# A change to a kernel

A Trainium2 kernel in raw Bass. Each change is traced through the code before it is run; then its result is given, and at the end why.

## The inputs

From the reference program:

~~~python
kernel_name = 'mk_conv_preact_d1_conv_nchw256_61aab5'
_drawn_inputs = setup_inputs
def setup_inputs(seed: int = 0):
    np.random.seed(seed)
    _w = jnp.asarray
    def _rec_inputs():
        import jax
        import jax.numpy as jnp
        _gk = jax.random.key(seed)
        x = -0.0002928 + 1 * jax.random.normal(jax.random.fold_in(_gk, 1), (4, 256, 64, 64), jnp.float32)
        return x
    x = _rec_inputs()
    def _L0_conv_setup():
        import jax, jax.numpy as jnp
        import numpy as np
        B, C, H, W = (4, 256, 64, 64)
        CQ = C // 4
        key = jax.random.key(seed)
        k1, k2, k3, k4, k5 = jax.random.split(key, 5)
        x = jax.random.normal(k1, (B, C, H, W), dtype=jnp.float32)
        Wq = jax.random.normal(k2, (CQ, C), dtype=jnp.float32) * (1.0 / np.sqrt(C))
        Wk = jax.random.normal(k3, (CQ, C), dtype=jnp.float32) * (1.0 / np.sqrt(C))
        Wv = jax.random.normal(k4, (C, C), dtype=jnp.float32) * (1.0 / np.sqrt(C))
        gamma = jax.random.normal(k5, (1,), dtype=jnp.float32)
        return {'x': x, 'Wq': Wq, 'Wk': Wk, 'Wv': Wv, 'gamma': gamma}
    _L0_conv_all = _L0_conv_setup()
    _L0_conv_in = {k: v for k, v in _L0_conv_all.items() if k in ('Wq', 'Wk', 'Wv', 'gamma', )}
    del _L0_conv_all
    return {
        "x": x,
        "L0_conv_Wq": _L0_conv_in["Wq"],
        "L0_conv_Wk": _L0_conv_in["Wk"],
        "L0_conv_Wv": _L0_conv_in["Wv"],
        "L0_conv_gamma": _L0_conv_in["gamma"],
    }
def setup_inputs(seed=0):
    import zlib
    import numpy as np
    out = dict(_drawn_inputs(seed))
    spreads = {}
    factors = {}
    for name, (base, spread) in spreads.items():
        noise = np.random.default_rng([zlib.crc32(name.encode()), seed]).standard_normal(out[name].shape)
        drawn = base * np.exp(spread * noise) if base else spread * noise
        out[name] = jnp.asarray(drawn.astype(out[name].dtype))
    for name, factor in factors.items():
        out[name] = (out[name] * factor).astype(out[name].dtype)
    return out
~~~

## The kernel

This version passes the check below. Parts that the changes do not touch are left out, as marked.

~~~python
import concourse.bass as bass
from concourse import mybir
from contextlib import ExitStack
def groupnorm_attention(nc, x, wqT, wkT, wvT, gamma, out):
    f32, f16, i32 = mybir.dt.float32, mybir.dt.float16, mybir.dt.int32
    ALU, ACT, AX = mybir.AluOpType, mybir.ActivationFunctionType, mybir.AxisListType
    BATCH, C, N = x.shape
    P = 128
    H = C // P
    CQ = wqT.shape[1]
    M = 256
    CPB = N // M
    K = BATCH * CPB
    T = N // P
    GT = 4
    G = T // GT
    GW = GT * M
    MB2 = M // P
    RING = 4
    FGW = 512
# ... lines 21 to 28 stand in the diff
    NQ = P // QP
    NB = M // QP
    CONSTS = 3 + 1 + 2 * NQ - 1
    EPS = 1e-5
    SHIFT = 8.0
    RSQRT_GUESS = 0x5F3759DF
    COEF = 22
    COEF_VAR = 10
# ... lines 37 to 51 stand in the diff
        def sb(name, shape, dt):
            return ctx.enter_context(nc.sbuf_tensor(name, shape, dt))
# ... lines 54 to 74 stand in the diff
        OT = sb("OT", [P, H, MB2, NQ, QP], f32)
        ATT = sb("ATT", [P, H, MB2, NQ, QP], f32)
# ... lines 77 to 84 stand in the diff
        alike = sb("alike", [P, P], f32)
        rden = sb("rden", [P, MB2], f32)
        stats = sb("stats", [P, H, NPC * 2, 6], f32)
        mv = sb("mv", [P, H, 2], f32)
        cm = sb("cm", [P, 32], f32)
        cv = sb("cv", [P, 32], f32)
        tm = sb("tm", [P, NG, GN], f32)
        tv = sb("tv", [P, NG, GN], f32)
        gmean = sb("gmean", [P, NG], f32)
        gvar = sb("gvar", [P, NG], f32)
        gr = sb("gr", [P, NG], f32)
        gt = sb("gt", [P, NG], f32)
        bm = sb("bm", [P, NG, GN], f32)
        br = sb("br", [P, NG, GN], f32)
        nmean = sb("nmean", [P, 32], f32)
# ... lines 100 to 108 stand in the diff
        x0_in = [sem(f"x0_in{i}") for i in range(NPC)]
        xin_in = sem("xin_in")
        xres_in = sem("xres_in")
        out_stored = [sem("out_stored0"), sem("out_stored1")]
        consts = sem("consts")
        places = sem("places")
        w_split = sem("w_split")
        w_hi = sem("w_hi")
        xin_read = sem("xin_read")
        x0_measured = sem("x0_measured")
        coef_step = sem("coef_step")
        coefs_ready = sem("coefs_ready")
        res_coefs = sem("res_coefs")
        xn_ready = sem("xn_ready")
        xh_ready = sem("xh_ready")
        xl_ready = [sem("xl_ready0"), sem("xl_ready1")]
# ... lines 125 to 136 stand in the diff
        mx_shared = sem("mx_shared")
        mxc_ready = sem("mxc_ready")
        mb_ready = sem("mb_ready")
        sub_ready = sem("sub_ready")
        exp_done = sem("exp_done")
        pl_ready = sem("pl_ready")
        weighed = sem("weighed")
        rden_ready = sem("rden_ready")
        osb_ready = sem("osb_ready")
        ot_ready = sem("ot_ready")
        osb_turned = sem("osb_turned")
        att_in = [sem(f"att_in{i}") for i in range(NQ)]
        res_ready = sem("res_ready")
        out_ready = sem("out_ready")
        last_ready = sem("last_ready")
        block = ctx.enter_context(nc.Block())
        def sc(s):
            k, g = divmod(s, G)
            first = (k % 2) * T * M + g * GW
# ... lines 156 to 172 stand in the diff
            for q in range(NPC):
# ... lines 174 to 179 stand in the diff
                b, j = divmod(k, CPB)
                sp.dma_start(xres[:, :, :], xv[b, :, :, j * M:(j + 1) * M]).then_inc(xres_in, 16)
            def store(k):
                b, j = divmod(k, CPB)
                if k == K - 1:
                    sp.wait_ge(last_ready, 1)
                else:
                    sp.wait_ge(out_ready, k + 1)
                sp.dma_start(ov[b, :, :, j * M:(j + 1) * M], RES[:, k % 2, :, :]).then_inc(out_stored[k % 2], 16)
            def regroup(k):
                sp.wait_ge(osb_turned, k + 1)
                if k > 0:
                    sp.wait_ge(out_ready, k)
                for q in range(NQ):
                    for i in range(NQ):
                        sp.dma_start(ATT[q * QP:(q + 1) * QP, :, :, i, :],
# ... lines 196 to 202 stand in the diff
                    regroup(k - 1)
                    store(k - 1)
                if k + 1 < K:
                    sp.wait_ge(res_ready, k + 1)
                    residual_input(k + 1)
                if b + 1 < BATCH:
                    p = j - STAT_FIRST + 1
                    if 0 <= p < NPC:
                        if p > 0:
                            sp.wait_ge(xin_read, b * NPC + p)
                        elif b > 0:
                            sp.wait_ge(xl_ready[1], NPC * (b + 1))
                            sp.wait_ge(xl_ready[0], NPC * (b + 1))
                        load(b + 1, p)
                    p = j - NORM_FIRST + 1
                    if j == STAT_FIRST + NPC - 1:
                        sp.wait_ge(xin_read, (b + 1) * NPC)
                        load(b + 1, 0)
# ... lines 221 to 226 stand in the diff
        @block.gpsimd
        def _(pool):
            pool.memset(V[:, :].rearrange("p (t w) -> p t w", w=VW)[:, :, C:C + 1], 1.0).then_inc(consts, 1)
            pool.memset(ident[:, :], 0.0).then_inc(consts, 1)
            pool.wait_ge(consts, 2)
            pool.affine_select(out=ident[:, :], in_=ident[:, :], compare_op=ALU.not_equal, fill=1.0,
                               base=0, pattern=[[-1, P]], channel_multiplier=1).then_inc(consts, 1)
            pool.memset(alike[:, :], 0.0).then_inc(consts, 1)
            for i, shift in enumerate(range(QP - P, P, QP)):
                pool.wait_ge(consts, 4 + i)
                pool.affine_select(out=alike[:, :], in_=alike[:, :], compare_op=ALU.not_equal, fill=1.0,
                                   base=shift, pattern=[[-1, P]], channel_multiplier=1).then_inc(consts, 1)
            for q in range(NPC):
                pool.wait_ge(xh_ready, 2 * q + 2)
                pool.tensor_tensor(XL[:, 1, piece(q)], x0[:, 1, piece(q)], XH[:, 1, piece(q)],
                                   ALU.subtract).then_inc(xl_ready[1], 1)
            def low_weights(s):
                pool.wait_ge(exp_done, s + 1)
                pool.tensor_tensor(PL[:, s % RING, :], sc(s), PH[:, s % RING, :], ALU.subtract).then_inc(pl_ready, 1)
            def residual(k):
                b = k // CPB
# ... lines 248 to 251 left out
                for h in range(H):
                    r = pool.tensor_scalar(RES[:, k % 2, h, :], xres[:, h, :], rscale[:, b % 2, h:h + 1],
                                           rbias[:, b % 2, h:h + 1], ALU.mult, ALU.add)
                r.then_inc(res_ready, 1)
            def add_attention(k):
                for q in range(NQ):
                    pool.wait_ge(att_in[q], 16 * NQ * (k + 1))
                pool.wait_ge(res_ready, k + 1)
                flat = "p h m q n -> p (h m q n)"
                r = RES[:, k % 2, :, :].rearrange("p h n -> p (h n)")
                pool.tensor_tensor(r, r, ATT[:, :, :, :, :].rearrange(flat), ALU.add).then_inc(out_ready, 1)
            def low_input(b, p):
                for h in range(H):
                    pool.wait_ge(xh_ready, 2 * (NPC * b + p) + h + 1)
                    pool.tensor_tensor(XL[:, h, piece(p)], xin[:, h, :], XH[:, h, piece(p)],
                                       ALU.subtract).then_inc(xl_ready[h], 1)
            for s in range(EXP_LEAD):
                low_weights(s)
            for n in range(K * G):
                k, g = divmod(n, G)
                b, j = divmod(k, CPB)
                if n + EXP_LEAD < K * G:
                    low_weights(n + EXP_LEAD)
                if g == 4:
                    residual(k)
                if g == 5 and k > 0:
                    add_attention(k - 1)
                if g == 6 and b + 1 < BATCH and NORM_FIRST <= j < NORM_FIRST + NPC:
                    low_input(b + 1, j - NORM_FIRST)
        @block.tensor
        def _(pe):
            mm = nc.tensor.matmul
            def project_fg(u, o):
                b, i = divmod(u, NFG)
# ... lines 286 to 301 stand in the diff
                        mm(o, xh, wvl[:, h, :], start=False, stop=False)
                        m = mm(o, xl, wvh[:, h, :], start=False, stop=h == H - 1)
                m.then_inc(v_ready, 1)
# ... lines 305 to 405 stand in the diff
                    act.wait_ge(weighed, s - RING + 1)
# ... lines 407 to 455 stand in the diff
                    for h in range(H):
                        nc.scalar.copy(XH[:, h, piece(p)], xin[:, h, :]).then_inc(xh_ready, 1)
        @block.vector
        def _(dve):
            ve = nc.vector
            def stepper(n, before):
                done = [before]
                def step(ins):
                    done[0] += 1
                    ins.then_inc(coef_step, 1)
                    dve.wait_ge(coef_step, n * COEF + done[0])
                return step, done
            def group_variances(n):
# ... lines 469 to 477 left out
                step(ve.tensor_reduce(gmean[:, :], tm[:, :, :], axis=AX.X, op=ALU.add))
# ... lines 479 to 481 left out
                step(ve.tensor_tensor(tm[:, :, :], tm[:, :, :], spread, ALU.subtract))
                step(ve.tensor_tensor(tm[:, :, :], tm[:, :, :], tm[:, :, :], ALU.mult))
                step(ve.tensor_tensor(tv[:, :, :], tv[:, :, :], tm[:, :, :], ALU.add))
                step(ve.tensor_reduce(gvar[:, :], tv[:, :, :], axis=AX.X, op=ALU.add))
                step(ve.tensor_scalar(gvar[:, :], gvar[:, :], 1.0 / GN, EPS, ALU.mult, ALU.add))
                assert done[0] == COEF_VAR
            def inverse_roots(n):
# ... lines 489 to 492 left out
                step(ve.tensor_scalar(gr[:, :].bitcast(i32), gt[:, :].bitcast(i32), -1.0, float(RSQRT_GUESS),
                                      ALU.mult, ALU.add))
                for _ in range(3):
                    step(ve.scalar_tensor_tensor(gt[:, :], gr[:, :], -0.5, gr[:, :], ALU.mult, ALU.mult))
                    step(ve.tensor_tensor(gt[:, :], gt[:, :], gvar[:, :], ALU.mult))
                    step(ve.scalar_tensor_tensor(gr[:, :], gt[:, :], 1.5, gr[:, :], ALU.add, ALU.mult))
                ve.transpose(nmean[:, :], bm[:, :, :].rearrange(flat))
                step(ve.tensor_copy(br[:, :, :], gr[:, :].unsqueeze(2).to_broadcast([P, NG, GN])))
                assert done[0] == COEF
                ve.transpose(nrstd[:, :], br[:, :, :].rearrange(flat)).then_inc(coefs_ready, 1)
                dve.wait_ge(coefs_ready, n + 1)
                ve.tensor_scalar(rscale[:, n % 2, :], nrstd[:, 0:H], 1.0, None, ALU.add)
                ve.scalar_tensor_tensor(rbias[:, n % 2, :], nmean[:, 0:H], -1.0, nrstd[:, 0:H],
# ... lines 506 to 532 stand in the diff
                    dve.wait_ge(places, 2)
                else:
# ... lines 535 to 545 stand in the diff
                if c > 0:
                    dve.wait_ge(sub_ready, c * G)
                ve.transpose(MB[:, 0:M], mxc[:, :].unsqueeze(2).to_broadcast([P, NB, QP])).then_inc(mb_ready, 1)
# ... lines 549 to 578 stand in the diff
                if k > 0:
                    for q in range(NQ):
                        dve.wait_ge(att_in[q], 16 * NQ * k)
                ve.transpose(OT[:, :, :, :, :].rearrange("p h m q n -> p h m (q n)"),
                             OSB[:, :, :].rearrange("p m (h c) -> p h m c", h=H)).then_inc(osb_turned, 1)
# ... lines 584 to 590 stand in the diff
            for i in range(NQ):
                last = ve.memset(place[i * QP:(i + 1) * QP, i, :], 1.0)
            last.then_inc(places, 1)
            ve.memset(cm[:, :], 0.0)
            ve.memset(cv[:, :], 1.0)
            for q in range(NPC):
                dve.wait_ge(x0_in[q], 16)
                for a in range(2 * q, 2 * q + 2):
                    for h in range(H):
                        last = ve.bn_stats(stats[:, h, a, :], x0[:, h, a * 512:(a + 1) * 512])
            last.then_inc(x0_measured, 1)
            dve.wait_ge(x0_measured, 1)
            group_variances(0)
            inverse_roots(0)
            for q in range(NPC + 1):
                if q < NPC:
                    for h in range(H):
                        last = normalise(x0[:, h, piece(q)], h)
                    last.then_inc(xn_ready, 1)
                if q > 0:
                    dve.wait_ge(xh_ready, 2 * q)
                    ve.tensor_tensor(XL[:, 0, piece(q - 1)], x0[:, 0, piece(q - 1)], XH[:, 0, piece(q - 1)],
                                     ALU.subtract).then_inc(xl_ready[0], 1)
                if q == 0:
# ... lines 615 to 666 stand in the diff
                        dve.wait_ge(xin_in, 16 * (2 * NPC * b + p + 1))
                        for a in range(2):
                            for h in range(H):
                                last = ve.bn_stats(stats[:, h, 2 * p + a, :], xin[:, h, a * 512:(a + 1) * 512])
                        last.then_inc(xin_read, 1)
                    if j == VARS_AT:
                        dve.wait_ge(xin_read, (b + 1) * NPC)
                        group_variances(b + 1)
                    if j == ROOTS_AT:
                        inverse_roots(b + 1)
                    if NORM_FIRST <= j < NORM_FIRST + NPC:
                        p = j - NORM_FIRST
                        dve.wait_ge(xin_in, 16 * (2 * NPC * b + NPC + p + 1))
# ... lines 680 to 682 left out
            divide(K - 1)
            scale_output(K - 1)
            add_residual(K - 1)
def kernel(**inputs):
# ... lines 687 to 692 left out
    arrays = {
        "x": x.reshape(b, c, hh * ww),
        "wqT": np.ascontiguousarray(np.transpose(inputs["L0_conv_Wq"])),
# ... lines 696 to 700 left out
    args = [nc.dram_tensor(n, a.shape, f32, kind="ExternalInput").ap() for n, a in arrays.items()]
# ... lines 702 to 705 left out
~~~

## The check

Each version is built for the chip and then run in the instruction-level simulator with its race detector on. The run must end, and the outputs must be finite and agree with the reference within bounds. A version can fail by a data race, a semaphore race, a deadlock, NaN or inf, wrong values, a read of memory that it has not written, or a refusal by the build. The simulator fills memory that was never written with NaN and refuses most reads of bytes that still belong to an earlier tile. The race detector takes semaphore waits and drains, with what follows from them, as order. Queue order serves between TensorE's matmuls and transposes, except in the row-tile case below; on another engine it does not order a compute instruction's write after an earlier compute instruction's read, whatever the distance. It also counts as data races, when nothing orders them, two engines on one PSUM bank and 32-partition quadrant, reads included; two matmuls from different row tiles of one tiling mode into one bank and quadrant; and two Pool instructions in which different Q7 cores both read or both write the same 16 partitions, the cores being counted from each operand's start partition. A wait on an engine's compute instruction covers its earlier compute instructions. Most reads of SBUF or PSUM bytes last written under another tensor's name are refused, padding included.

## Change 1, to the kernel above

~~~diff
--- before.py
+++ after.py
@@ -21,8 +21,8 @@
     NFG = N // FGW
     NPC = 4
     PC = N // NPC
-    VW = C + 2 + C
-    VL0 = C + 2
+    VW = 528
+    VL0 = 264
     GN = 8
     NG = 32 // GN
     QP = 32
@@ -37,15 +37,21 @@
     SUB_LEAD = 4
     EXP_LEAD = 3
     FG_FIRST = CPB - 3
-    V_FIRST = CPB - 1
+    OB = 3
     STAT_FIRST = 1
     VARS_AT = 5
     ROOTS_AT = 6
     NORM_FIRST = 7
     assert 2 * CQ == P and C == H * P and G == NFG == 8 and MB2 == 2 and CPB == 16
-    FG_AT = {(FG_FIRST, 3 + i): i for i in range(5)} | {(FG_FIRST + 1, 3 + i): 5 + i for i in range(3)}
-    V_AT = {(V_FIRST, 3 + i): i for i in range(4)}
-    V_LATE = {(0, 3 + i): 4 + i for i in range(4)}
+    MID, END = 0, 1
+    FG_AT = {place: i for i, place in enumerate(
+        [(FG_FIRST, g, END) for g in (0, 1, 3, 4, 5, 6)] + [(FG_FIRST + 1, g, END) for g in (0, 1)])}
+    V_AT = {place: i for i, place in enumerate(
+        [(CPB - 1, 0, END)] + [(CPB - 1, g, e) for g in (1, 3, 4, 5, 6) for e in (MID, END)])}
+    V_LATE = {place: len(V_AT) + i for i, place in enumerate(
+        [(0, 0, END), (0, 1, MID), (0, 1, END), (0, 3, MID), (0, 3, END)])}
+    NV = 2 * G
+    assert len(FG_AT) == NFG and len(V_AT) + len(V_LATE) == NV
     xv = x.rearrange("b (h p) n -> b p h n", p=P)
     ov = out.rearrange("b (h p) n -> b p h n", p=P)
     with ExitStack() as ctx:
@@ -54,21 +60,21 @@
         def sem(name):
             return ctx.enter_context(nc.semaphore(name))
         F1 = sb("F1", [P, N], f16)
-        G1 = sb("G1", [P, N], f16)
-        GL = sb("GL", [P, N], f16)
+        GG = sb("GG", [P, 2, N], f16)
+        G1, GL = GG[:, 0, :], GG[:, 1, :]
         V = sb("V", [P, T * VW], f16)
         XH = sb("XH", [P, H, N], f16)
         XL = sb("XL", [P, H, N], f16)
-        wqk = sb("wqk", [P, H, P], f32)
-        wv = sb("wv", [P, H, C], f32)
-        wqkh = sb("wqkh", [P, H, P], f16)
-        wqkl = sb("wqkl", [P, H, P], f16)
+        wqkh = sb("wqkh", [P, H, P + CQ], f16)
+        wqkl = sb("wqkl", [P, H, P + CQ], f16)
         wvh = sb("wvh", [P, H, C], f16)
         wvl = sb("wvl", [P, H, C], f16)
         gam = sb("gam", [P, 1], f32)
         ident = sb("ident", [P, P], f32)
         SC = sb("SC", [P, 2 * T * M], f32)
         x0 = SC[:, T * M:2 * T * M].rearrange("p (h n) -> p h n", h=H)
+        wqk = SC[:, 0:H * (P + CQ)].rearrange("p (h q) -> p h q", h=H)
+        wv = SC[:, H * (P + CQ):H * (P + CQ + C)].rearrange("p (h v) -> p h v", h=H)
         PH = sb("PH", [P, RING, GW], f16)
         PL = sb("PL", [P, RING, GW], f16)
         OSB = sb("OSB", [P, MB2, C], f32)
@@ -77,8 +83,9 @@
         RES = sb("RES", [P, 2, H, M], f32)
         xin = sb("xin", [P, H, PC], f32)
         xres = sb("xres", [P, H, M], f32)
-        MX = sb("MX", [P, 2 * M], f32)
-        MT = sb("MT", [P, 2 * M], f32)
+        XM = sb("XM", [P, GW], f32)
+        MX = sb("MX", [P, M], f32)
+        MT = sb("MT", [P, M], f32)
         mxs = sb("mxs", [P, NQ, NB], f32)
         mxc = sb("mxc", [P, NB], f32)
         place = sb("place", [P, NQ, NB], f32)
@@ -100,9 +107,8 @@
         nrstd = sb("nrstd", [P, 32], f32)
         rscale = sb("rscale", [P, 2, H], f32)
         rbias = sb("rbias", [P, 2, H], f32)
-        O = ctx.enter_context(nc.psum_tensor("O", [P, 2, MB2, 512], f32))
-        S = ctx.enter_context(nc.psum_tensor("S", [P, GW], f32))
-        XM = ctx.enter_context(nc.psum_tensor("XM", [P, 512], f32))
+        O = ctx.enter_context(nc.psum_tensor("O", [P, OB, 512], f32))
+        S = ctx.enter_context(nc.psum_tensor("S", [P, 2, GW], f32))
         MB = ctx.enter_context(nc.psum_tensor("MB", [P, 512], f32))
         mxq = MB[:, M:M + NB]
         w_in = sem("w_in")
@@ -125,12 +131,14 @@
         fg_ready = sem("fg_ready")
         fg_hi = sem("fg_hi")
         fg_done = sem("fg_done")
+        g_in = [sem(f"g_in{i}") for i in range(NFG)]
         v_ready = sem("v_ready")
         v_hi = sem("v_hi")
         v_done = sem("v_done")
         s_ready = sem("s_ready")
         s_stored = sem("s_stored")
         s_maxed = sem("s_maxed")
+        mx_ready = sem("mx_ready")
         mx_turned = sem("mx_turned")
         mxq_ready = sem("mxq_ready")
         mxs_ready = sem("mxs_ready")
@@ -156,17 +164,24 @@
             return SC[:, first:first + GW]
         def piece(p):
             return slice(p * PC, (p + 1) * PC)
-        def late_values(k, g):
+        def halves(u):
+            top, bottom = slice(0, CQ), slice(CQ, P)
+            return (bottom, top) if u % 2 else (top, bottom)
+        def bank(k, m):
+            return O[:, (MB2 * k + m) % OB, :]
+        def spare(k):
+            return O[:, (MB2 * k + 2) % OB, :]
+        def next_v(k, g, at):
             b, j = divmod(k, CPB)
-            if (j, g) in V_AT and b + 1 < BATCH:
-                return (b + 1) * G + V_AT[j, g]
-            if (j, g) in V_LATE and b > 0:
-                return b * G + V_LATE[j, g]
+            if (j, g, at) in V_AT and b + 1 < BATCH:
+                return (b + 1) * NV + V_AT[j, g, at]
+            if (j, g, at) in V_LATE and b > 0:
+                return b * NV + V_LATE[j, g, at]
             return None
-        def next_fg(k, g):
+        def next_fg(k, g, at):
             b, j = divmod(k, CPB)
-            if (j, g) in FG_AT and b + 1 < BATCH:
-                return (b + 1) * NFG + FG_AT[j, g]
+            if (j, g, at) in FG_AT and b + 1 < BATCH:
+                return (b + 1) * NFG + FG_AT[j, g, at]
             return None
         @block.sync
         def _(sp):
@@ -174,6 +189,7 @@
                 sp.dma_start(x0[:, :, piece(q)], xv[0, :, :, piece(q)]).then_inc(x0_in[q], 16)
             sp.dma_start(wqk[:, :, 0:CQ], wqT.rearrange("(h p) q -> p h q", p=P)).then_inc(w_in, 16)
             sp.dma_start(wqk[:, :, CQ:P], wkT.rearrange("(h p) q -> p h q", p=P)).then_inc(w_in, 16)
+            sp.dma_start(wqk[:, :, P:P + CQ], wqT.rearrange("(h p) q -> p h q", p=P)).then_inc(w_in, 16)
             sp.dma_start(wv[:, :, :], wvT.rearrange("(h p) v -> p h v", p=P)).then_inc(w_in, 16)
             sp.dma_start(gam[:, :], gamma).then_inc(w_in, 16)
             def residual_input(k):
@@ -196,7 +212,14 @@
                                      OT[i * QP:(i + 1) * QP, :, :, q, :]).then_inc(att_in[q], 16)
             def load(b, p):
                 sp.dma_start(xin[:, :, :], xv[b, :, :, piece(p)]).then_inc(xin_in, 16)
+            def double_g(u):
+                f, g = halves(u)
+                n = slice(u % NFG * FGW, (u % NFG + 1) * FGW)
+                sp.wait_ge(fg_done, u + 1)
+                sp.dma_start(GG[f, :, n], GG[g, :, n]).then_inc(g_in[u % NFG], 16)
             residual_input(0)
+            for u in range(NFG):
+                double_g(u)
             for k in range(K):
                 b, j = divmod(k, CPB)
                 if k > 0:
@@ -221,6 +244,9 @@
                     elif 0 < p < NPC:
                         sp.wait_ge(xl_ready[1], NPC * (b + 1) + p)
                         load(b + 1, p)
+                    for place, i in FG_AT.items():
+                        if place[0] == j:
+                            double_g((b + 1) * NFG + i)
             store(K - 1)
             for parity in range(2):
                 sp.wait_ge(out_stored[parity], 16 * K // 2)
@@ -286,16 +312,16 @@
                 for h in range(H):
                     pe.wait_ge(xl_ready[h], b * NPC + i // 2 + 1)
                 n = slice(i * FGW, (i + 1) * FGW)
+                w = slice(i % 2 * CQ, i % 2 * CQ + P)
                 for h in range(H):
-                    mm(o, wqkh[:, h, :], XH[:, h, n], start=h == 0, stop=False)
-                    mm(o, wqkl[:, h, :], XH[:, h, n], start=False, stop=False)
-                    m = mm(o, wqkh[:, h, :], XL[:, h, n], start=False, stop=h == H - 1)
+                    mm(o, wqkh[:, h, w], XH[:, h, n], start=h == 0, stop=False)
+                    mm(o, wqkl[:, h, w], XH[:, h, n], start=False, stop=False)
+                    m = mm(o, wqkh[:, h, w], XL[:, h, n], start=False, stop=h == H - 1)
                 m.then_inc(fg_ready, 1)
-            def project_v(u, pair):
-                g = u % G
-                for i in range(GT):
-                    t = g * GT + i
-                    o = O[:, pair, i // 2, (i % 2) * C:(i % 2 + 1) * C]
+            def project_v(u, bank):
+                for i in range(2):
+                    t = u % NV * 2 + i
+                    o = bank[:, i * C:(i + 1) * C]
                     for h in range(H):
                         xh, xl = XH[:, h, t * P:(t + 1) * P], XL[:, h, t * P:(t + 1) * P]
                         mm(o, xh, wvh[:, h, :], start=h == 0, stop=False)
@@ -305,101 +331,130 @@
             def scores(q):
                 k, g = divmod(q, G)
                 cols = slice((k % CPB) * M, (k % CPB + 1) * M)
-                if q > 0:
-                    pe.wait_ge(s_stored, q)
-                for i in range(GT):
-                    f = F1[:, (g * GT + i) * P:(g * GT + i + 1) * P]
-                    mm(S[:, i * M:(i + 1) * M], f, G1[:, cols], start=True, stop=False)
-                    m = mm(S[:, i * M:(i + 1) * M], f, GL[:, cols], start=False, stop=True)
-                m.then_inc(s_ready, 1)
-            def weigh(n):
+                def rows(a, i):
+                    t = (g + a) * GT + i
+                    return slice(t * P, (t + 1) * P)
+                def to(a, i):
+                    return S[:, a, i * M:(i + 1) * M]
+                for a in range(2):
+                    if q > 0:
+                        pe.wait_ge(s_maxed, q)
+                        pe.wait_ge(s_stored, q - 1 + a)
+                    for i in (0, 2):
+                        mm(to(a, i), F1[:, rows(a, i)], G1[:, cols], start=True, stop=False)
+                for i in (0, 2, 1, 3):
+                    for a, half in enumerate((slice(0, CQ), slice(CQ, P))):
+                        mm(to(a, i), F1[half, rows(a, i)], GL[half, cols], start=i % 2 == 1, stop=i % 2 == 0)
+                for a in range(2):
+                    for i in (1, 3):
+                        m = mm(to(a, i), F1[:, rows(a, i)], G1[:, cols], start=False, stop=True)
+                    m.then_inc(s_ready, 1)
+            def weigh(n, m):
                 k, g = divmod(n, G)
-                pe.wait_ge(pl_ready, n + 1)
+                o = bank(k, m)
                 for i in range(GT):
                     t = g * GT + i
                     vh = V[:, t * VW:t * VW + C + 1]
                     vl = V[:, t * VW + VL0:t * VW + VL0 + C]
-                    for m in range(MB2):
-                        o = O[:, k % 2, m, :]
-                        cols = slice(i * M + m * P, i * M + (m + 1) * P)
-                        mm(o[:, 0:C + 1], PH[:, n % RING, cols], vh, start=t == 0, stop=False)
-                        mm(o[:, 0:C], PH[:, n % RING, cols], vl, start=False, stop=False)
-                        w = mm(o[:, 0:C + 1], PL[:, n % RING, cols], vh, start=False, stop=t == T - 1)
-                w.then_inc(weighed, 1)
-            def share_maxima(c, bank):
+                    cols = slice(i * M + m * P, i * M + (m + 1) * P)
+                    mm(o[:, 0:C + 1], PH[:, n % RING, cols], vh, start=t == 0, stop=False)
+                    mm(o[:, 0:C], PH[:, n % RING, cols], vl, start=False, stop=False)
+                    w = mm(o[:, 0:C + 1], PL[:, n % RING, cols], vh, start=False, stop=t == T - 1)
+                if m == MB2 - 1:
+                    w.then_inc(weighed, 1)
+            def share_maxima(c, o):
                 pe.wait_ge(mxs_ready, c + 1)
-                mm(bank[:, 0:NQ * NB], alike[:, :], mxs[:, :, :].rearrange("p i j -> p (i j)"),
+                mm(o[:, 0:NQ * NB], alike[:, :], mxs[:, :, :].rearrange("p i j -> p (i j)"),
                    start=True, stop=True).then_inc(mx_shared, 1)
             def turn_output(k):
                 pe.wait_ge(osb_ready, MB2 * (k + 1))
                 for h in range(H):
                     for m in range(MB2):
-                        r = nc.tensor.transpose(O[:, k % 2, 0, h * M + m * P:h * M + (m + 1) * P],
+                        r = nc.tensor.transpose(spare(k)[:, h * M + m * P:h * M + (m + 1) * P],
                                                 OSB[:, m, h * P:(h + 1) * P], ident[:, :])
                 r.then_inc(ot_ready, 1)
             pe.wait_ge(consts, CONSTS)
             pe.wait_ge(w_split, 2)
-            for i in range(NFG + 3):
-                if i < NFG:
-                    if i >= 4:
-                        pe.wait_ge(fg_done, i - 3)
-                    project_fg(i, O[:, i // 2 % 2, i % 2, :])
-                if i >= 3:
-                    pe.wait_ge(fg_done, i - 2)
-                    scores(i - 3)
-            for g in range(G):
-                scores(G + g)
-                if g == 1:
-                    share_maxima(0, O[:, 0, 1, :])
-                    pe.wait_ge(mxc_ready, 1)
-                if g >= 2:
-                    pe.wait_ge(v_done, g - 1 if g < G - 1 else g)
-                project_v(g, (g + 1) % 2 if g < G - 1 else 1)
+            for i in range(NFG):
+                if i >= OB:
+                    pe.wait_ge(fg_done, i - OB + 1)
+                project_fg(i, O[:, i % OB, :])
+                if i % 2 == 1 and i >= 3:
+                    pe.wait_ge(fg_done, i - 1)
+                    if i == 3:
+                        pe.wait_ge(g_in[0], 16)
+                    scores((i // 2 - 1) * 2)
+            pe.wait_ge(fg_done, NFG)
+            scores(G - 2)
+            for u in range(NV):
+                if u >= 2:
+                    pe.wait_ge(v_done, u - 1)
+                project_v(u, O[:, u % 2, :])
+                if u % 2 == 1 and u < G:
+                    scores(G + u - 1)
+                if u == 8:
+                    share_maxima(0, O[:, 2, :])
+            def extra(k, g, at):
+                u = next_fg(k, g, at)
+                if u is not None:
+                    pe.wait_ge(osb_ready, MB2 * k)
+                    pe.wait_ge(mxc_ready, k + (2 if g > 2 else 1))
+                    pe.wait_ge(fg_done, u)
+                    project_fg(u, spare(k))
+                u = next_v(k, g, at)
+                if u is not None:
+                    pe.wait_ge(osb_ready, MB2 * k)
+                    pe.wait_ge(mxc_ready, k + (2 if g > 2 else 1))
+                    pe.wait_ge(v_done, u)
+                    project_v(u, spare(k))
             for n in range(K * G):
                 k, g = divmod(n, G)
-                b = k // CPB
-                if k + 2 < K:
+                b, j = divmod(k, CPB)
+                if g % 2 == 0 and k + 2 < K:
                     nb, i = divmod(k + 2, CPB)
                     if i == 0:
-                        pe.wait_ge(fg_done, nb * NFG + g + 1)
+                        pe.wait_ge(fg_done, nb * NFG + g + 2)
+                    if g == 0 and i % 2 == 0 and k + 2 > 2:
+                        pe.wait_ge(g_in[i // 2], 16 * (nb + 1))
                     scores(n + 2 * G)
-                if g == 2 and k == 0:
-                    pe.wait_ge(v_done, G)
-                u = next_fg(k, g)
-                if u is not None:
+                pe.wait_ge(pl_ready, n + 1)
+                if g == 0:
+                    pe.wait_ge(mxc_ready, k + 1)
+                    if j == FG_FIRST + 1 and b + 1 < BATCH:
+                        pe.wait_ge(fg_done, (b + 1) * NFG + 6)
+                    if j == FG_FIRST + 2 and b + 1 < BATCH:
+                        pe.wait_ge(fg_done, (b + 2) * NFG)
+                if j == 0:
+                    pe.wait_ge(v_done, b * NV + 2 * g + 2 if b else NV)
+                if g == 0 and j == 1:
+                    pe.wait_ge(v_done, (b + 1) * NV)
+                weigh(n, 0)
+                extra(k, g, MID)
+                if g == 2 and k + 1 < K:
                     pe.wait_ge(osb_ready, MB2 * k)
-                    pe.wait_ge(mxc_ready, k + 2)
-                    pe.wait_ge(fg_done, u - 1)
-                    project_fg(u, O[:, (k + 1) % 2, u % 2, :])
-                u = late_values(k, g)
-                if u is not None:
-                    pe.wait_ge(osb_ready, MB2 * k)
-                    pe.wait_ge(mxc_ready, k + 2)
-                    pe.wait_ge(v_done, u)
-                    project_v(u, (k + 1) % 2)
-                if g == 0:
-                    if k >= 2:
-                        pe.wait_ge(osb_ready, MB2 * (k - 1))
-                    pe.wait_ge(mxc_ready, k + 1)
-                    if k % CPB in (FG_FIRST + 1, FG_FIRST + 2):
-                        pe.wait_ge(fg_done, min(b + 1, BATCH - 1) * NFG + (5 if k % CPB == FG_FIRST + 1 else 8))
-                if g == 0 and k % CPB == 0:
-                    pe.wait_ge(v_done, b * G + len(V_AT) if b else G - 1)
-                if g == 0 and k % CPB == 1:
-                    pe.wait_ge(v_done, (b + 1) * G)
-                if b > 0 and k % CPB == 0 and g >= len(V_AT):
-                    pe.wait_ge(v_done, b * G + g + 1)
-                weigh(n)
-                if g == 2 and k + 1 < K:
-                    share_maxima(k + 1, O[:, (k + 1) % 2, 1, :])
+                    if j == FG_FIRST and b + 1 < BATCH:
+                        pe.wait_ge(fg_done, (b + 1) * NFG + 2)
+                    if j == FG_FIRST + 1 and b + 1 < BATCH:
+                        pe.wait_ge(fg_done, (b + 2) * NFG)
+                    if j == CPB - 1:
+                        pe.wait_ge(v_done, (b + 1) * NV + 3)
+                    if j == 0 and b > 0:
+                        pe.wait_ge(v_done, b * NV + len(V_AT) + 3)
+                    share_maxima(k + 1, spare(k))
+                if g == 0 and k > 0:
+                    pe.wait_ge(osb_ready, MB2 * (k - 1) + 1)
+                weigh(n, 1)
+                extra(k, g, END)
             turn_output(K - 1)
         @block.scalar
         def _(act):
             def store(q):
                 act.wait_ge(s_ready, q + 1)
+                if q % 2 == 1:
+                    act.wait_ge(s_maxed, q)
                 if q >= 2 * G:
                     act.wait_ge(pl_ready, q - 2 * G + 1)
-                nc.scalar.activation(sc(q), S[:, :], ACT.Copy).then_inc(s_stored, 1)
+                nc.scalar.activation(sc(q), S[:, q % 2, :], ACT.Copy).then_inc(s_stored, 1)
             def exps(s):
                 act.wait_ge(sub_ready, s + 1)
                 if s >= RING:
@@ -407,49 +462,57 @@
                 nc.scalar.activation(PH[:, s % RING, :], sc(s), ACT.Exp, bias=SHIFT)
                 nc.scalar.activation(sc(s), sc(s), ACT.Exp, bias=SHIFT).then_inc(exp_done, 1)
             def round_fg(u, o):
+                f, g = halves(u)
                 n = slice(u % NFG * FGW, (u % NFG + 1) * FGW)
                 act.wait_ge(fg_ready, u + 1)
-                nc.scalar.copy(F1[0:CQ, n], o[0:CQ, :])
-                nc.scalar.copy(G1[CQ:P, n], o[CQ:P, :])
-                nc.scalar.copy(G1[0:CQ, n], o[CQ:P, :]).then_inc(fg_hi, 1)
-            def round_v(u, pair):
-                first = u % G * GT * VW
-                vh = V[:, first:first + GT * VW].rearrange("p (t w) -> p t w", w=VW)[:, :, 0:C]
+                nc.scalar.copy(F1[f, n], o[f, :])
+                nc.scalar.copy(G1[g, n], o[g, :]).then_inc(fg_hi, 1)
+            def round_v(u, o):
+                first = u % NV * 2 * VW
+                vh = V[:, first:first + 2 * VW].rearrange("p (t w) -> p t w", w=VW)[:, :, 0:C]
                 act.wait_ge(v_ready, u + 1)
-                nc.scalar.copy(vh, O[:, pair, :, :].rearrange("p m (t c) -> p (m t) c", c=C)).then_inc(v_hi, 1)
-            act.wait_ge(w_in, 64)
+                nc.scalar.copy(vh, o.rearrange("p (t c) -> p t c", c=C)).then_inc(v_hi, 1)
+            def extra(k, g, at):
+                u = next_fg(k, g, at)
+                if u is not None:
+                    round_fg(u, spare(k))
+                u = next_v(k, g, at)
+                if u is not None:
+                    round_v(u, spare(k))
+            act.wait_ge(w_in, 80)
             nc.scalar.copy(wqkh[:, :, :], wqk[:, :, :])
             nc.scalar.copy(wvh[:, :, :], wv[:, :, :]).then_inc(w_hi, 1)
             for q in range(NPC):
                 act.wait_ge(xn_ready, q + 1)
                 for h in range(H):
                     nc.scalar.copy(XH[:, h, piece(q)], x0[:, h, piece(q)]).then_inc(xh_ready, 1)
-            for i in range(NFG + 3):
-                if i < NFG:
-                    round_fg(i, O[:, i // 2 % 2, i % 2, :])
-                if i >= 3:
+            for i in range(NFG):
+                round_fg(i, O[:, i % OB, :])
+                if i % 2 == 1 and i >= 3:
+                    if i == 3:
+                        for h in range(H):
+                            act.wait_ge(xl_ready[h], NPC)
                     store(i - 3)
-            for g in range(G):
-                if g == 0:
-                    for h in range(H):
-                        act.wait_ge(xl_ready[h], NPC)
-                store(G + g)
-                round_v(g, (g + 1) % 2 if g < G - 1 else 1)
-                if g >= G - EXP_LEAD:
-                    exps(g - G + EXP_LEAD)
+                    store(i - 2)
+            store(G - 2)
+            store(G - 1)
+            for u in range(NV):
+                round_v(u, O[:, u % 2, :])
+                if u % 2 == 1 and u < G:
+                    store(G + u - 1)
+                    store(G + u)
+            for s in range(EXP_LEAD):
+                exps(s)
             for n in range(K * G):
                 k, g = divmod(n, G)
                 b, j = divmod(k, CPB)
-                if k + 2 < K:
-                    store(n + 2 * G)
-                u = next_fg(k, g)
-                if u is not None:
-                    round_fg(u, O[:, (k + 1) % 2, u % 2, :])
-                u = late_values(k, g)
-                if u is not None:
-                    round_v(u, (k + 1) % 2)
                 if n + EXP_LEAD < K * G:
                     exps(n + EXP_LEAD)
+                if g % 2 == 0 and k + 2 < K:
+                    store(n + 2 * G)
+                    store(n + 2 * G + 1)
+                extra(k, g, MID)
+                extra(k, g, END)
                 if g == 6 and b + 1 < BATCH and NORM_FIRST <= j < NORM_FIRST + NPC:
                     p = j - NORM_FIRST
                     act.wait_ge(xn_ready, (b + 1) * NPC + p + 1)
@@ -506,27 +569,33 @@
                                         ALU.mult, ALU.mult).then_inc(res_coefs, 1)
             def normalise(buf, h):
                 return ve.tensor_scalar(buf, buf, nmean[:, h:h + 1], nrstd[:, h:h + 1], ALU.subtract, ALU.mult)
-            def maximum(q, half):
-                g = q % G
-                part = sc(q)[:, half * 2 * M:(half + 1) * 2 * M]
-                if half == 0:
+            def fold_maxima(c):
+                dve.wait_ge(s_maxed, G * (c + 1))
+                if c > 0:
+                    dve.wait_ge(mx_turned, c)
+                ve.tensor_reduce(MX[:, :], XM[:, :].rearrange("p (i m) -> p m i", i=GT), axis=AX.X,
+                                 op=ALU.max).then_inc(mx_ready, 1)
+            def maximum(q):
+                c, g = divmod(q, G)
+                scores = S[:, q % 2, :]
+                dve.wait_ge(s_ready, q + 1)
+                if g == 0:
+                    return
+                if g == 1:
+                    dve.wait_ge(s_stored, q)
+                    if c > 0:
+                        dve.wait_ge(mx_ready, c)
+                    ve.tensor_tensor(XM[:, :], scores, sc(q - 1), ALU.max).then_inc(s_maxed, 2)
+                    return
+                if q % 2 == 0:
                     dve.wait_ge(s_stored, q + 1)
-                if q > 0 or half > 0:
-                    dve.wait_ge(s_maxed, 2 * q + half)
-                if g == 0 and half == 0:
-                    ve.tensor_copy(XM[:, :], part).then_inc(s_maxed, 1)
-                    return
-                if g == G - 1 and half == 1:
-                    if q >= 2 * G:
-                        dve.wait_ge(mx_turned, q // G)
-                    ve.tensor_tensor(MX[:, :], part, XM[:, :], ALU.max).then_inc(s_maxed, 1)
-                else:
-                    ve.tensor_tensor(XM[:, :], part, XM[:, :], ALU.max).then_inc(s_maxed, 1)
+                dve.wait_ge(s_maxed, q + 1 if q % 2 == 0 else q - 1)
+                ve.tensor_tensor(XM[:, :], scores, XM[:, :], ALU.max).then_inc(s_maxed, 1)
             def quadrant_maxima(c):
-                dve.wait_ge(s_maxed, 2 * G * (c + 1))
+                dve.wait_ge(mx_ready, c + 1)
                 ve.transpose(MT[:, :], MX[:, :]).then_inc(mx_turned, 1)
                 dve.wait_ge(mx_turned, c + 1)
-                ve.tensor_reduce(mxq, MT[:, :].rearrange("p (e j n) -> p j e n", e=2, j=NB), axis=AX.XY,
+                ve.tensor_reduce(mxq, MT[:, :].rearrange("p (j n) -> p j n", j=NB), axis=AX.X,
                                  op=ALU.max).then_inc(mxq_ready, 1)
                 dve.wait_ge(mxq_ready, c + 1)
                 if c == 0:
@@ -535,11 +604,11 @@
                     dve.wait_ge(mx_shared, c)
                 ve.tensor_tensor(mxs[:, :, :], place[:, :, :], mxq.unsqueeze(1).to_broadcast([P, NQ, NB]),
                                  ALU.mult).then_inc(mxs_ready, 1)
-            def column_maxima(c, bank):
+            def column_maxima(c, o):
                 dve.wait_ge(mx_shared, c + 1)
                 if c > 0:
                     dve.wait_ge(mb_ready, c)
-                ve.tensor_reduce(mxc[:, :], bank[:, 0:NQ * NB].rearrange("p (i j) -> p j i", i=NQ), axis=AX.X,
+                ve.tensor_reduce(mxc[:, :], o[:, 0:NQ * NB].rearrange("p (i j) -> p j i", i=NQ), axis=AX.X,
                                  op=ALU.max).then_inc(mxc_ready, 1)
             def spread_maxima(c):
                 dve.wait_ge(mxc_ready, c + 1)
@@ -549,30 +618,40 @@
             def subtract(s):
                 k = s // G
                 dve.wait_ge(mb_ready, k + 1)
+                dve.wait_ge(s_stored, s + 1)
                 tile = sc(s).rearrange("p (i m) -> p i m", i=GT)
                 ve.tensor_tensor(tile, tile, MB[:, 0:M].unsqueeze(1).to_broadcast([P, GT, M]),
                                  ALU.subtract).then_inc(sub_ready, 1)
             def low_fg(u, o):
+                f, g = halves(u)
                 n = slice(u % NFG * FGW, (u % NFG + 1) * FGW)
                 dve.wait_ge(fg_hi, u + 1)
-                ve.tensor_tensor(F1[CQ:P, n], o[0:CQ, :], F1[0:CQ, n], ALU.subtract)
-                ve.tensor_tensor(GL[0:CQ, n], o[CQ:P, :], G1[CQ:P, n], ALU.subtract)
-                ve.tensor_tensor(GL[CQ:P, n], o[CQ:P, :], G1[CQ:P, n], ALU.subtract).then_inc(fg_done, 1)
-            def low_v(u, pair):
-                first = u % G * GT * VW
-                group = V[:, first:first + GT * VW].rearrange("p (t w) -> p t w", w=VW)
+                ve.tensor_tensor(F1[g, n], o[f, :], F1[f, n], ALU.subtract)
+                ve.tensor_tensor(GL[g, n], o[g, :], G1[g, n], ALU.subtract).then_inc(fg_done, 1)
+            def low_v(u, o):
+                first = u % NV * 2 * VW
+                group = V[:, first:first + 2 * VW].rearrange("p (t w) -> p t w", w=VW)
                 dve.wait_ge(v_hi, u + 1)
-                ve.tensor_tensor(group[:, :, VL0:VL0 + C], O[:, pair, :, :].rearrange("p m (t c) -> p (m t) c", c=C),
+                ve.tensor_tensor(group[:, :, VL0:VL0 + C], o.rearrange("p (t c) -> p t c", c=C),
                                  group[:, :, 0:C], ALU.subtract).then_inc(v_done, 1)
+            def extra(k, g, at):
+                u = next_fg(k, g, at)
+                if u is not None:
+                    low_fg(u, spare(k))
+                u = next_v(k, g, at)
+                if u is not None:
+                    low_v(u, spare(k))
             def divide(k):
                 dve.wait_ge(weighed, (k + 1) * G)
-                ve.reciprocal(rden[:, :], O[:, k % 2, :, C]).then_inc(rden_ready, 1)
+                for m in range(MB2):
+                    r = ve.reciprocal(rden[:, m:m + 1], bank(k, m)[:, C:C + 1])
+                r.then_inc(rden_ready, 1)
             def scale_output(k):
                 dve.wait_ge(rden_ready, k + 1)
                 if k > 0:
                     dve.wait_ge(osb_turned, k)
                 for m in range(MB2):
-                    ve.tensor_scalar(OSB[:, m, :], O[:, k % 2, m, 0:C], rden[:, m:m + 1], gam[:, :],
+                    ve.tensor_scalar(OSB[:, m, :], bank(k, m)[:, 0:C], rden[:, m:m + 1], gam[:, :],
                                      ALU.mult, ALU.mult).then_inc(osb_ready, 1)
             def turn_blocks(k):
                 dve.wait_ge(osb_ready, MB2 * (k + 1))
@@ -584,7 +663,7 @@
             def add_residual(k):
                 dve.wait_ge(res_ready, k + 1)
                 dve.wait_ge(ot_ready, 1)
-                ve.tensor_tensor(RES[:, k % 2, :, :], O[:, k % 2, 0, :].rearrange("p (h m) -> p h m", h=H),
+                ve.tensor_tensor(RES[:, k % 2, :, :], spare(k).rearrange("p (h m) -> p h m", h=H),
                                  RES[:, k % 2, :, :], ALU.add).then_inc(last_ready, 1)
             ve.memset(place[:, :, :], 0.0).then_inc(places, 1)
             dve.wait_ge(places, 1)
@@ -615,52 +694,51 @@
                     dve.wait_ge(w_hi, 1)
                     ve.tensor_tensor(wqkl[:, :, :], wqk[:, :, :], wqkh[:, :, :], ALU.subtract).then_inc(w_split, 1)
                     ve.tensor_tensor(wvl[:, :, :], wv[:, :, :], wvh[:, :, :], ALU.subtract).then_inc(w_split, 1)
-            for i in range(NFG + 3):
-                if i < NFG:
-                    low_fg(i, O[:, i // 2 % 2, i % 2, :])
-                if i >= 3:
-                    maximum(i - 3, 0)
-                    maximum(i - 3, 1)
-            for g in range(G):
-                if g == 0:
+            for i in range(NFG):
+                low_fg(i, O[:, i % OB, :])
+                if i % 2 == 1 and i >= 3:
+                    maximum(i - 2)
+                    maximum(i - 3)
+            maximum(G - 1)
+            maximum(G - 2)
+            fold_maxima(0)
+            for u in range(NV):
+                low_v(u, O[:, u % 2, :])
+                if u % 2 == 1 and u < G:
+                    maximum(G + u)
+                    maximum(G + u - 1)
+                if u == 5:
                     quadrant_maxima(0)
-                if g == 1:
-                    column_maxima(0, O[:, 0, 1, :])
+                if u == G - 1:
+                    fold_maxima(1)
+                if u == 10:
+                    column_maxima(0, O[:, 2, :])
                     spread_maxima(0)
-                if g < G - 1:
-                    maximum(G + g, 0)
-                low_v(g, (g + 1) % 2 if g < G - 1 else 1)
-                if g < G - 1:
-                    maximum(G + g, 1)
-                if g >= G - SUB_LEAD:
-                    subtract(g - G + SUB_LEAD)
+            for s in range(SUB_LEAD):
+                subtract(s)
             for n in range(K * G):
                 k, g = divmod(n, G)
                 b, j = divmod(k, CPB)
-                q = n + 2 * G - 1
-                if q < K * G:
-                    maximum(q, 0)
                 if g == 0 and k > 0:
                     divide(k - 1)
+                    scale_output(k - 1)
+                if g % 2 == 0 and k + 2 < K:
+                    maximum(n + 2 * G + 1)
                 if n + SUB_LEAD < K * G:
                     subtract(n + SUB_LEAD)
-                if g == 0 and k > 0:
-                    scale_output(k - 1)
-                if q < K * G:
-                    maximum(q, 1)
+                if g % 2 == 0 and k + 2 < K:
+                    maximum(n + 2 * G)
+                if g == 7 and k + 2 < K:
+                    fold_maxima(k + 2)
+                if g == 1 and k > 0:
+                    turn_blocks(k - 1)
                 if g == 1 and k + 1 < K:
                     quadrant_maxima(k + 1)
-                if g == 1 and k > 0:
-                    turn_blocks(k - 1)
                 if g == 3 and k + 1 < K:
-                    column_maxima(k + 1, O[:, (k + 1) % 2, 1, :])
+                    column_maxima(k + 1, spare(k))
                     spread_maxima(k + 1)
-                u = next_fg(k, g)
-                if u is not None:
-                    low_fg(u, O[:, (k + 1) % 2, u % 2, :])
-                u = late_values(k, g)
-                if u is not None:
-                    low_v(u, (k + 1) % 2)
+                extra(k, g, MID)
+                extra(k, g, END)
                 if g == 5 and b + 1 < BATCH:
                     if STAT_FIRST <= j < STAT_FIRST + NPC:
                         p = j - STAT_FIRST
~~~

### Trace

1. Hunks in order.
- Constants: VW=528, VL0=264, OB=3; FG_AT, V_AT, V_LATE keyed (j, g, MID/END); NV=16.
- SBUF: G1 and GL become halves of `GG`; wqk and wv alias SC; wqkh/wqkl are 192 wide; XM moves to SBUF; MX and MT halve.
- PSUM: O has 3 banks, S has 2x1024, MB has 1.
- Semaphores: g_in[0..7] and mx_ready are new.
- Helpers: halves, bank, spare, next_v, next_fg.
- SP: a third wqk DMA (w_in reaches 80) and `double_g` copies within GG.
- PE: parity weight slice, two-tile project_v, paired scores with half-row GL matmuls, weigh split by m, new waits.
- ACT: store(q) from S[:, q%2], round_fg and round_v by unit.
- DVE: fold_maxima, new maximum, low_fg with two ops, divide per m, reordered loops.

2. Space. PSUM: O 3 banks, S 8192 B = 4 banks, MB 1 bank: 8 of 8. SBUF: SC 65536 + F1 8192 + GG 16384 + V 33792 + XH and XL 32768 = 156672. Split weights 3584, gam and ident 516, PH and PL 16384, OSB/OT/ATT 6144, RES 4096, xin 8192, xres 2048, XM/MX/MT 6144 bring it to 203780. The small tensors add about 2.3 KB: near 206.1 KB against about 212,800 B. It fits.

3. Does SC's aliasing lose the weights? wqk and wv take columns 0..895 and x0 starts at 8192. The first overwrite is `store(0)`, which follows s_ready 1. PE waits `w_split, 2` first, and that follows w_hi and w_in 80, so both ACT's and DVE's reads are done. Store(8), over x0, is preceded on ACT by `act.wait_ge(xl_ready[h], NPC)`. Closed.

4. Projection layout. Unit 0: w=0:128 gives q on top and k at the bottom; halves give f=top. Unit 1: w=64:192 gives k on top and q at the bottom; f=bottom. F1[f] holds high q, F1[g] holds low q, G1[g] and GL[g] hold k. `double_g` fills GG[f] from GG[g], so the f half of every G column comes from a DMA alone.

5. Scores arithmetic. Group g+a is unit g+a, and g is even. For a=0 the high q is on top and the GL matmul uses the top; for a=1 both are at the bottom. High·GL is added and only low·low is dropped. In a bank, i=0 opens and closes before i=1 opens with start=True; i=2 and i=3 do the same in the next bank. The Trainium skill's page on PSUM says a start clears bits over the bank, not data, so finished sums survive. Do the two row tiles share a bank? a=0 writes S banks 0 and 1, a=1 writes banks 2 and 3. No.

6. S between engines. Pair (0,1): store(0) reads S[:,0]; maximum(1) waits s_stored 1, reads S[:,1] and adds 2; store(1) waits s_maxed 1. Pair (2,3): maximum(3) waits s_maxed 2 and makes 3; store(3) waits 3; maximum(2) waits s_stored 3 and makes 4. Scores(4) waits s_maxed 4 with s_stored 3, then 4 for a=1. Eight increments per chunk agree with `G * (c + 1)`. ACT and DVE never share a bank here. Closed.

7. Maxima. fold(c) waits s_maxed and mx_turned c. Maximum at g=1 of the next chunk waits mx_ready c before overwriting XM. Transpose and reduce over n give column 32j+n per quadrant, and share_maxima joins the quadrants. MT is rewritten only after the prior mxq_ready wait. Closed.

8. O banks. k=0: 0, 1, spare 2; k=1: 2, 0, spare 1. Bank (k+1,0) is spare(k), and bank (k+1,1) is bank(k,0). `pe.wait_ge(osb_ready, MB2 * (k - 1) + 1)` guards the latter before weigh(n, 1). The extras wait osb_ready 2k, mxc_ready and the previous unit's done count. At j=14, g=0, fg_done (b+1)*8+6 covers the six units at j=13. Closed.

9. Deadlock, at n=8k: DVE divides after weigh(8k-1), which precedes scores(8k+16) on PE. Maximum(n+17) needs s_ready n+18 and s_stored n+17; store(n+16) needs pl_ready n+1, whose exponential was issued earlier. SP's double_g at j=13 waits for the g=6 unit, and regroup(13) comes after that. No cycle.

10. Is every DMA-filled half of GG waited for before PE reads it? G columns of chunk j lie in unit j//2. Initially `if i == 3: pe.wait_ge(g_in[0], 16)` covers scores(0), and chunks 0 and 1 read only columns 0..511, which are unit 0. Closed for those.

11. First main trip: n=0, k=0, g=0. `scores(n + 2 * G)` is scores(16), chunk 2, with cols 512:768, which is unit 1. divmod(2, 16) gives nb=0, i=2. The guard is `if g == 0 and i % 2 == 0 and k + 2 > 2`, and 2 > 2 is false, so the g_in[1] wait is skipped. For k=2, i=4, it waits g_in[2] at 16; a middle trip, k=14, i=0, waits g_in[0] at 32; the last eligible, k=60, i=14, waits g_in[7] at 64.

12. Does anything else order the unit 1 copy before scores(16)? That copy is `sp.dma_start(GG[f, :, n], GG[g, :, n])` with u=1, f=64:128, columns 512:1024, signalled only on g_in[1]. Scores(16) reads G1 over all 128 partitions and GL's bottom half there. PE's earlier waits are consts, w_split, the input splits, fg_done, g_in[0], v_done, mxs_ready, s_maxed and s_stored. fg_done precedes the DMA's issue, not its completion. g_in[0] belongs to an earlier DMA. No ACT, DVE or Pool instruction leading to those counts waits on g_in[1] or on a later SP transfer that depends on it. The Trainium skill's DMA page also says that only the full completion semaphore shows that data landed; the same queue is not a substitute for that wait. The first wait on g_in[1] comes at k=16 with value 32. The access stays unordered.

13. Would it show as values first? The copy is issued after fg_done 2, long before scores(16), so the bytes have probably landed and the numbers would look right. The detector goes by waits rather than by elapsed time.

14. Weighing: banks, counts, space and arithmetic close. One fault stands and does not depend on the schedule: PE's read of GG unit 1, partitions 64..127, in scores(16) has no wait on the DMA that writes it. The forecast is a data race between that SP DMA write and the TensorE read.

Verdict before the run: it fails with a data race (chance of passing: 5 in 100).

### Result

The version failed with a data race.

~~~text
RaceCondition: Single-core race (core 0)
READ(GG) without proper synchronization with prior op WRITE(GG) that updates g_in1 to 16, but this READ only waited on g_in1 >= 0. The prior op is SDMA packets on HWDGE queue of SP (qSPDynamicHW) engines 0,1,2,3,4,5,6,7,8,9,10,11,12,13,14,15 (#11 on engine 0).
Prior Instruction I-65 :  SP DMACopy wait:S[fg_done]>=2 out=[dt.float16@GG_set+524800:[[8192, 64], [4096, 2], [1, 512]]] in=[dt.float16@GG_set+512:[[8192, 64], [4096, 2], [1, 512]]] queue=qSPDynamicHW mode=Copy oob_is_err=True cce_op=AluOpType.bypass single_packet=False ant_dge_precooked=False  update:S[g_in1]+=16
Current Instruction I-3821 :  PE Matmult wait:S[s_stored]>=15 out=[dt.float32@S_set:[[2048, 128], [1, 256]]] in=[dt.float16@GG_set+512:[[8192, 128], [1, 256]], dt.float16@F1_set:[[4096, 128], [1, 128]]] start_tensor_calc=True stop_tensor_calc=False tile_size=(128, 128) tile_position=(0, 0) 
~~~

## Trying a fix

Steps 11 and 12 found this: I-3821 reads GG for `scores(16)` having only waited on g_in1 >= 0, while I-65 raises it to 16. A sibling slip is patched too: V unit 10's `low_v` reads `spare(15)`, but the `weigh` reusing that bank waits only for v_done 18, not 27.

~~~diff
--- before.py
+++ after.py
@@ -415,5 +415,5 @@
                     if i == 0:
                         pe.wait_ge(fg_done, nb * NFG + g + 2)
-                    if g == 0 and i % 2 == 0 and k + 2 > 2:
+                    if g == 0 and i % 2 == 0:
                         pe.wait_ge(g_in[i // 2], 16 * (nb + 1))
                     scores(n + 2 * G)
@@ -426,5 +426,5 @@
                         pe.wait_ge(fg_done, (b + 2) * NFG)
                 if j == 0:
-                    pe.wait_ge(v_done, b * NV + 2 * g + 2 if b else NV)
+                    pe.wait_ge(v_done, b * NV + max(2 * g + 2, len(V_AT)) if b else NV)
                 if g == 0 and j == 1:
                     pe.wait_ge(v_done, (b + 1) * NV)
~~~

At k=0 PE now waits for g_in[1] at 16; SP issues that copy after fg_done 2, so nothing circular appears. From the second batch on, the first `weigh` of chunk j=0 waits for all 11 early V units, the last of which DVE finishes in the loop trip two earlier, without needing that `weigh`. No count or space changes. The remaining risk is another fault beyond the first race, in the steady trips that the stopped run never reached. Chance of passing: 77 in 100.

The patched version passed the check.

The run confirms that both edits together pass the check; it was not run on a chip. The guard edit cures the raced read. No run tested the `v_done` edit alone, so by the code it closes a race that no message showed. Nothing of the change is given up. A `g_in[1]` wait just before the main loop would also serve.

## Why change 1 failed

The Trainium skill's DMA page gives the deciding rule: only the completion semaphore's full count shows that a transfer landed. `fg_done` releases the copy and shows nothing of its end. Before the change ACT and DVE wrote every half of G1 and GL, so `fg_done` covered them.

On a chip nothing guarantees the bytes. The copy is released long before, so it has likely landed; not run.

The trace in hindsight. The forecast was right. Step 11 decided it with "2 > 2 is false"; step 12 ruled out other orders. The message settles both.

Step 8's "Closed" and step 14's "One fault stands" are false. `V_AT` has 1 + 5*2 = 11 units. The last, at j=15, g=6, END, uses `spare(15)` = bank 2, and `weigh(128, 0)` writes `bank(16, 0)` = bank 2. PE waits `v_done` 18 there and had waited 26 before that unit, yet its reads end at 27. This second race is read from the code; no run reported it. The patched version removes it: max(2, 11) gives 27.

Step 7's "column 32j+n" is false: n is reduced away, so the column is 32j plus the partition within the quadrant. Its "waits mx_ready c" is one short: fold(c) raises `mx_ready` to c + 1, and the maximum at g=1 of the next chunk waits for c + 1.

To carry over. When a DMA newly fills part of an operand, list the first reader of each unit and evaluate its wait's guard at the first trip. When a PSUM bank passes from side work to an accumulation, check that the waits before its first write cover the last side unit's reads.
